# Narrower running-maximum tiles with two buffers per MX bank, and the softmax shift transpose moved from PJ into spare columns of the score banks

A Trainium2 kernel in raw Bass, reviewed for correctness before it was run.

## The reference

~~~python
import numpy as np
import jax
import jax.numpy as jnp
def _softmax(x, axis=-1):
    return jax.nn.softmax(x, axis=axis)
def _gelu(x):
    return jax.nn.gelu(x, approximate=True)
def _silu(x):
    return jax.nn.silu(x)
def _sigmoid(x):
    return jax.nn.sigmoid(x)
def _layernorm(x, axis=-1, eps=1e-5):
    m = jnp.mean(x, axis=axis, keepdims=True)
    v = jnp.var(x, axis=axis, keepdims=True)
    return (x - m) / jnp.sqrt(v + eps)
def _scatter_add(tgt, idx, src, axis=0):
    return tgt.at[idx].add(src)
def _segment_sum(src, seg, n):
    return jax.ops.segment_sum(src, seg, n)
kernel_name = 'mk_conv_preact_d1_conv_nchw512_015b0d'
def setup_inputs(seed: int = 0):
    np.random.seed(seed)
    _w = jnp.asarray
    def _rec_inputs():
        import jax
        import jax.numpy as jnp
        _gk = jax.random.key(seed)
        x = -0.0001732 + 1 * jax.random.normal(jax.random.fold_in(_gk, 1), (4, 512, 48, 48), jnp.float32)
        return x
    x = _rec_inputs()
    def _L0_conv_setup():
        import jax, jax.numpy as jnp
        import numpy as np
        HEADS = 8
        key = jax.random.key(seed)
        ks = jax.random.split(key, 6)
        b, c, w, h = (4, 512, 48, 48)
        qc, vc = (512, 512)
        s = 1.0 / np.sqrt(c)
        return {'x': jax.random.normal(ks[0], (b, c, w, h), dtype=jnp.float32), 'Wq': jax.random.normal(ks[1], (qc, c), dtype=jnp.float32) * s, 'Wk': jax.random.normal(ks[2], (qc, c), dtype=jnp.float32) * s, 'Wv': jax.random.normal(ks[3], (vc, c), dtype=jnp.float32) * s, 'Wsc': jax.random.normal(ks[4], (vc, c), dtype=jnp.float32) * s, 'gamma': jax.random.normal(ks[5], (1, vc, 1, 1), dtype=jnp.float32)}
    _L0_conv_all = _L0_conv_setup()
    _L0_conv_in = {k: v for k, v in _L0_conv_all.items() if k in ('Wq', 'Wk', 'Wv', 'Wsc', 'gamma', )}
    del _L0_conv_all
    return {
        "x": x,
        "L0_conv_Wq": _L0_conv_in["Wq"],
        "L0_conv_Wk": _L0_conv_in["Wk"],
        "L0_conv_Wv": _L0_conv_in["Wv"],
        "L0_conv_Wsc": _L0_conv_in["Wsc"],
        "L0_conv_gamma": _L0_conv_in["gamma"],
    }
def reference(x, L0_conv_Wq, L0_conv_Wk, L0_conv_Wv, L0_conv_Wsc, L0_conv_gamma):
    import jax
    import jax.numpy as jnp
    def _L0_conv_ref(x, Wq, Wk, Wv, Wsc, gamma):
        import jax, jax.numpy as jnp
        import numpy as np
        HEADS = 8
        b, c, w, h = x.shape
        n = w * h
        dq = Wq.shape[0] // HEADS
        dv = Wv.shape[0] // HEADS
        q = jnp.einsum('bchw,oc->bohw', x, Wq).reshape(b, HEADS, dq, n)
        k = jnp.einsum('bchw,oc->bohw', x, Wk).reshape(b, HEADS, dq, n)
        v = jnp.einsum('bchw,oc->bohw', x, Wv).reshape(b, HEADS, dv, n)
        attn = jax.nn.softmax(jnp.einsum('bhdn,bhdm->bhnm', q, k), axis=-1)
        out = jnp.einsum('bhnm,bhdm->bnhd', attn, v)
        out = out.reshape(b, w, h, HEADS * dv).transpose(0, 3, 1, 2)
        sc = jnp.einsum('bchw,oc->bohw', x, Wsc)
        return gamma * out + sc
    def _gn(v, G=32, eps=1e-5):
        B_, C_, H_, W_ = v.shape
        g = v.reshape(B_, G, C_ // G, H_, W_)
        m = jnp.mean(g, axis=(2, 3, 4), keepdims=True)
        s = jnp.var(g, axis=(2, 3, 4), keepdims=True)
        return ((g - m) / jnp.sqrt(s + eps)).reshape(v.shape)
    def _ln_c(v, eps=1e-6):
        m = jnp.mean(v, axis=1, keepdims=True)
        s = jnp.var(v, axis=1, keepdims=True)
        return (v - m) / jnp.sqrt(s + eps)
    def _ln_t(v, eps=1e-5):
        m = jnp.mean(v, axis=-1, keepdims=True)
        s = jnp.var(v, axis=-1, keepdims=True)
        return (v - m) / jnp.sqrt(s + eps)
    def _to_tokens(v):
        B_, C_, H_, W_ = v.shape
        return v.reshape(B_, C_, H_ * W_).transpose(0, 2, 1)
    def _from_tokens(t, like):
        B_, C_, H_, W_ = like.shape
        return t.transpose(0, 2, 1).reshape(B_, C_, H_, W_)
    x = x + _L0_conv_ref(_gn(x), L0_conv_Wq, L0_conv_Wk, L0_conv_Wv, L0_conv_Wsc, L0_conv_gamma)
    return x
_drawn_inputs = setup_inputs
def setup_inputs(seed=0):
    import zlib
    import numpy as np
    out = dict(_drawn_inputs(seed))
    spreads = {}
    factors = {}
    for name, (base, spread) in spreads.items():
        noise = np.random.default_rng([zlib.crc32(name.encode()), seed]).standard_normal(out[name].shape)
        drawn = base * np.exp(spread * noise) if base else spread * noise
        out[name] = jnp.asarray(drawn.astype(out[name].dtype))
    for name, factor in factors.items():
        out[name] = (out[name] * factor).astype(out[name].dtype)
    return out
~~~

## The kernel before

This version passed the check below.

~~~python
from contextlib import ExitStack
import concourse.bass as bass
from concourse import mybir
F32 = mybir.dt.float32
F16 = mybir.dt.float16
BF16 = mybir.dt.bfloat16
ALU = mybir.AluOpType
ACT = mybir.ActivationFunctionType
AX = mybir.AxisListType
P = 128
BATCH, C, N = 4, 512, 48 * 48
HEADS = 8
D = C // HEADS
CT = C // P
PAIRS = HEADS // 2
CH = 384
NCH = N // CH
QT = CH // P
MT = N // P
KT = N // CH
V1 = 2 * D + 1
AW = D + 1
OW = AW + 1
PB = 4
GROUP = C // 32
EPS = 1e-5
WS = 64.0
QS = 8.0
ONE = 256.0
SS = QS * QS
SHARE = 320
BLOCKS = BATCH * PAIRS
CHUNKS = BLOCKS * NCH
DS = MT // 2
STEPS = CHUNKS * MT
TOPS = CHUNKS * MT
LEAD = MT + 4
KH, DH, DL, QH, QL = range(5)
AHEAD = (("k", 0), ("k", 1), ("k", 2), ("k", 3), ("k", 4), ("k", 5), ("q", 0), ("v", 0), ("v", 1),
         ("v", 2), ("v", 3), ("v", 4), ("v", 5), ("q", 1), ("q", 2), ("q", 3), ("q", 4), ("q", 5))
FIRST = tuple(("k", c) for c in range(NCH)) + (("q", 0),)
BESIDE = (("q", 1), ("v", 0), ("v", 1), ("v", 2), ("v", 3), ("v", 4), ("v", 5), ("q", 2), ("q", 3),
          ("q", 4), ("q", 5))
def slot_unit(n, m):
    if m == DS - 1:
        return None
    if m < 2:
        return ("sc", n)
    g, c = divmod(n, NCH)
    if g + 1 == BLOCKS:
        return None
    kind, part = AHEAD[3 * c + m // 2 - 1]
    return (kind, g + 1, part)
def root_unit(n, m):
    g, c = divmod(n, NCH)
    if m == 0 and g % PAIRS == 0 and g // PAIRS + 1 < BATCH and c in (3, 4):
        return ("r", g // PAIRS + 1, c - 3)
    return None
def units():
    out = [("r", 0, 0), ("r", 0, 1)]
    out += [(kind, 0, c) for kind, c in FIRST + BESIDE]
    out.append(("c", 0))
    for n in range(CHUNKS):
        for m in range(DS):
            if root_unit(n, m):
                out.append(root_unit(n, m))
            if m == DS - 1 and n + 1 < CHUNKS:
                out.append(("c", n + 1))
            if m % 2 == 1 and slot_unit(n, m):
                out.append(slot_unit(n, m))
            if m == DS - 1 and n:
                out.append(("f", n - 1))
    out.append(("f", CHUNKS - 1))
    return out
UNITS = units()
PLACE = {u: i for i, u in enumerate(UNITS)}
BY_ACT = ("k", "c")
LEFT = {}
for _u in UNITS:
    LEFT[_u] = 1 + sum(1 for x in LEFT if (x[0] in BY_ACT) == (_u[0] in BY_ACT))
UPPER = {u: i + 1 for i, u in enumerate(u for u in UNITS if u[0] in "qv")}
KCOUNT = {u: i + 1 for i, u in enumerate(u for u in UNITS if u[0] == "k")}
OPENING = 2 + len(FIRST) + len(BESIDE) + 1
def build(nc, x, wq, wk, wv, wsc, gamma, out):
    ctx = ExitStack()
    with ctx:
        def sb(name, shape, dt):
            return ctx.enter_context(nc.sbuf_tensor(name, shape, dt))
        def sem(name):
            return ctx.enter_context(nc.semaphore(name))
        QK = sb("QK", [P, 2, 5, N], F16)
        V = sb("V", [P, 2, MT, 2 * V1], F16)
        X = sb("X", [P, 2, 2, CT, N], F16)
        WT = sb("WT", [P, 4, 2, CT, C], F16)
        PE32 = sb("PE32", [P, PB, 2 * CH], F32)
        PLO = sb("PLO", [P, PB, 2 * CH], F16)
        KF = sb("KF", [P, (MT + 2) * P], F32)
        DF = sb("DF", [P, CH], F32)
        xr = sb("xr", [P, 3, CH], F32)
        attn = sb("attn", [P, 2, CH], F32)
        Oe = sb("Oe", [P, 2, QT, AW], F32)
        gx = sb("gx", [P, CT, CH], F32)
        CR = sb("CR", [P, CH], F16)
        ones = sb("ones", [P, P], F16)
        c16 = sb("c16", [P, QT, P], F16)
        identf = sb("identf", [P, P], F32)
        identh = sb("identh", [P, P], F16)
        gmat = sb("gmat", [P, P], F32)
        mx3 = sb("mx3", [P, 2, 2, MT], F32)
        cmx = sb("cmx", [P, 2, QT], F32)
        rc = sb("rc", [P, 2, QT, 1], F32)
        stat = sb("stat", [P, CT, NCH * 6], F32)
        mv = sb("mv", [P, CT, 2], F32)
        gam = sb("gam", [P, PAIRS], F32)
        gn = sb("gn", [P, 11, CT], F32)
        gn_mean, gn_dev, gn_sq, gn_var, gn_ve, gn_root, gn_r, gn_a, gn_b, gn_rstd, gn_bias = (
            gn[:, i, :] for i in range(11))
        SL = [ctx.enter_context(nc.psum_tensor(f"SL{i}", [P, 2, 512], F32)) for i in range(2)]
        MX = ctx.enter_context(nc.psum_tensor("MX", [P, 2, 512], F32))
        OB = ctx.enter_context(nc.psum_tensor("OB", [P, 512], F32))
        PJ = ctx.enter_context(nc.psum_tensor("PJ", [P, 512], F32))
        SLB = [SL[i][:, h, :] for i in range(2) for h in range(2)]
        wnat = QK[:, :, :, :].rearrange("p a i n -> p (a i n)").bitcast(F32)[:, 0:4 * CT * C].rearrange(
            "p (w t c) -> p w t c", w=4, t=CT)
        first = X[:, 1, :, :, :].rearrange("p a t n -> p (a t n)").bitcast(F32).rearrange(
            "p (c t n) -> p c t n", c=NCH, t=CT)
        def bank(u):
            i = PLACE[u]
            if i < 2 or i >= OPENING - 1:
                return PJ
            return (PJ, *SLB)[(i - 2) % 5]
        def same_bank_before(u):
            i = PLACE[u]
            if i == 0:
                return None
            if i < 2 or i >= OPENING:
                return UNITS[i - 1]
            if i == OPENING - 1:
                return UNITS[max(k for k in range(i) if bank(UNITS[k]) is PJ)]
            if i - 2 == 0:
                return UNITS[1]
            return UNITS[i - 5] if i - 5 >= 2 else None
        s_const = sem("s_const")
        s_wld = [sem(f"s_wld{i}") for i in range(4)]
        s_gam = sem("s_gam")
        s_cc0 = sem("s_cc0")
        s_w = sem("s_w")
        s_wh = sem("s_wh")
        s_wf = sem("s_wf")
        s_x0 = [sem(f"s_x0{i}") for i in range(NCH)]
        s_pj = sem("s_pj")
        s_pja = sem("s_pja")
        s_pjd = sem("s_pjd")
        s_upper = sem("s_upper")
        s_kf = sem("s_kf")
        s_df = sem("s_df")
        s_dh = sem("s_dh")
        s_dk = sem("s_dk")
        s_mx = sem("s_mx")
        s_mxf = sem("s_mxf")
        s_cc = sem("s_cc")
        s_score = sem("s_score")
        s_exp = sem("s_exp")
        s_rest = sem("s_rest")
        s_restp = sem("s_restp")
        s_av = sem("s_av")
        s_oe = sem("s_oe")
        s_rc = sem("s_rc")
        s_wt = sem("s_wt")
        s_y = sem("s_y")
        s_fo = sem("s_fo")
        s_ld = [sem(f"s_ld{i}") for i in range(3)]
        s_st = [sem(f"s_st{i}") for i in range(3)]
        s_gx = sem("s_gx")
        s_gst = sem("s_gst")
        s_gt = sem("s_gt")
        s_gh = sem("s_gh")
        s_gl = sem("s_gl")
        s_gno = sem("s_gno")
        s_gv = sem("s_gv")
        s_gn = sem("s_gn")
        s_gn0 = sem("s_gn0")
        s_gs = sem("s_gs")
        s_rstd = sem("s_rstd")
        block = ctx.enter_context(nc.Block())
        def rows_of(n):
            g, c = divmod(n, NCH)
            b, j = divmod(g, PAIRS)
            return slice(b * C + j * P, b * C + (j + 1) * P), slice(c * CH, (c + 1) * CH)
        def stats_part(n, m):
            g, c = divmod(n, NCH)
            if g % PAIRS or g // PAIRS + 1 == BATCH or c > 2 or m == 4:
                return None
            return (g // PAIRS, 2 * c + (m > 4), m - 5 * (m > 4))
        def norm_part(n, m, late):
            g, c = divmod(n, NCH)
            if g % PAIRS != 1 or g // PAIRS + 1 == BATCH or not 0 <= m - late < CT:
                return None
            return (g // PAIRS, c, m - late)
        @block.sync
        def _(sp):
            def load_piece(b, p):
                rows = x[b * C:(b + 1) * C, :].rearrange("(t p) n -> p t n", p=P)
                sp.dma_start(gx[:, :, :], rows[:, :, p * CH:(p + 1) * CH]).then_inc(s_gx, 16)
            def load_x(n):
                rows, cols = rows_of(n)
                if n >= 3:
                    sp.wait_ge(s_st[n % 3], 16 * (n // 3))
                sp.dma_start(xr[:, n % 3, :], x[rows, cols]).then_inc(s_ld[n % 3], 16)
            def store(n):
                rows, cols = rows_of(n)
                sp.wait_ge(s_fo, n + 1)
                sp.dma_start(out[rows, cols], xr[:, n % 3, :]).then_inc(s_st[n % 3], 16)
            rows = x[0:C, :].rearrange("(t p) n -> p t n", p=P)
            for c in range(NCH):
                sp.dma_start(first[:, c, :, :], rows[:, :, c * CH:(c + 1) * CH]).then_inc(s_x0[c], 16)
                if c in (1, 3, 4, 5):
                    w = (1, 3, 4, 5).index(c)
                    src = (wk, wq, wv, wsc)[w].rearrange("(t p) c -> p t c", p=P)
                    sp.dma_start(wnat[:, w, :, :], src).then_inc(s_wld[w], 16)
            for j in range(PAIRS):
                sp.dma_start(gam[:, j:j + 1], gamma[j * P:(j + 1) * P].rearrange("(p o) -> p o", o=1)
                             ).then_inc(s_gam, 16)
            load_x(0)
            for n in range(CHUNKS):
                g, c = divmod(n, NCH)
                b, j = divmod(g, PAIRS)
                if n >= 2:
                    store(n - 2)
                if n + 1 < CHUNKS:
                    load_x(n + 1)
                if j == 0 and b + 1 < BATCH and c < 3:
                    for p in (2 * c, 2 * c + 1):
                        if p:
                            sp.wait_ge(s_gst, NCH * (b + 1) + p)
                        elif b:
                            sp.wait_ge(s_gno, NCH * b)
                        load_piece(b + 1, p)
                if j == 1 and b + 1 < BATCH:
                    if c:
                        sp.wait_ge(s_gno, NCH * b + c)
                    else:
                        sp.wait_ge(s_gst, NCH * (b + 2))
                    load_piece(b + 1, c)
            store(CHUNKS - 2)
            store(CHUNKS - 1)
            for s in range(3):
                sp.wait_ge(s_st[s], 16 * (CHUNKS // 3))
        @block.tensor
        def _(pe):
            PARTS3 = [(0, 0), (0, 1), (1, 0)]
            WEIGHT = {"k": 0, "q": 1, "sc": 3}
            def left(u):
                if u[0] in BY_ACT:
                    pe.wait_ge(s_pja, LEFT[u])
                else:
                    pe.wait_ge(s_pjd, LEFT[u])
            def project(u, lo=0, hi=2):
                kind, dst = u[0], bank(u)
                if kind == "sc":
                    g, c = divmod(u[1], NCH)
                else:
                    g, c = u[1], u[2]
                b, j = divmod(g, PAIRS)
                if lo == 0:
                    if same_bank_before(u):
                        left(same_bank_before(u))
                    if b == 0 and PLACE[u] < OPENING:
                        pe.wait_ge(s_gl, NCH if kind == "v" else c + 1)
                    if b and j == 0 and kind == "k":
                        pe.wait_ge(s_gno, NCH * b)
                terms = [(wp, p, t) for t in range(CT) for wp, p in PARTS3]
                if kind == "v":
                    work = [(i, *x) for i in range(QT) for x in terms]
                else:
                    work = [(0, *x) for x in terms]
                half = len(work) // 2
                for i, wp, p, t in work[lo * half:hi * half]:
                    edge = dict(start=(wp, p, t) == terms[0], stop=(wp, p, t) == terms[-1])
                    if kind == "v":
                        m = c * QT + i
                        last = pe.matmul(dst[:, i * P:(i + 1) * P], X[:, b % 2, p, t, m * P:(m + 1) * P],
                                         WT[:, 2, wp, t, j * P:(j + 1) * P], **edge)
                    else:
                        last = pe.matmul(dst[:, 0:CH], WT[:, WEIGHT[kind], wp, t, j * P:(j + 1) * P],
                                         X[:, b % 2, p, t, c * CH:(c + 1) * CH], **edge)
                if hi == 2:
                    last.then_inc(s_pj, 1)
            def root(u):
                left(same_bank_before(u)) if same_bank_before(u) else None
                pe.wait_ge(s_gv, 3 * u[1] + 1 + u[2])
                pe.matmul(PJ[:, 0:CT], gmat[:, :], gn_var if u[2] else mv[:, :, 0], start=True,
                          stop=True).then_inc(s_pj, 1)
            def shift_rows(n):
                u = ("c", n)
                left(same_bank_before(u))
                pe.wait_ge(s_cc, 3 * n + 3)
                for i in range(QT):
                    last = pe.matmul(PJ[:, i * P:(i + 1) * P], c16[:, i, :], identh[:, :], start=True, stop=True)
                last.then_inc(s_pj, 1)
            def turn(n):
                u = ("f", n)
                left(same_bank_before(u))
                pe.wait_ge(s_wt, n + 1)
                for i in range(QT):
                    last = pe.transpose(PJ[:, i * P:(i + 1) * P], attn[:, n % 2, i * P:(i + 1) * P], identf[:, :])
                last.then_inc(s_pj, 1)
            def top(U):
                n, k = divmod(U, MT)
                g, c = divmod(n, NCH)
                i, t = divmod(k, KT)
                if k == 0:
                    left(("q", g, c))
                    left(("k", g, NCH - 1))
                if U:
                    pe.wait_ge(s_mxf, U)
                for h in range(2):
                    r = slice(h * D, (h + 1) * D)
                    last = pe.matmul(MX[:, h, 0:CH], QK[r, g % 2, QH, c * CH + i * P:c * CH + (i + 1) * P],
                                     QK[r, g % 2, KH, t * CH:(t + 1) * CH], start=True, stop=True)
                last.then_inc(s_mx, 1)
            def score(n, k):
                g, c = divmod(n, NCH)
                s = n * MT + k
                if s >= 2:
                    pe.wait_ge(s_exp, s - 1)
                else:
                    for u in UNITS[OPENING - 6:OPENING - 1]:
                        left(u)
                if k == 0:
                    pe.wait_ge(s_pja, LEFT["c", n])
                    pe.wait_ge(s_dk, KCOUNT["k", g, NCH - 1])
                q = slice(c * CH, (c + 1) * CH)
                keys = slice(k * P, (k + 1) * P)
                if k < 2:
                    for h in range(2):
                        r = slice(h * D, (h + 1) * D)
                        pe.matmul(SL[k % 2][:, h, 0:CH], ones[r, :], CR[r, :], start=True, stop=False,
                                  skip_group_check=True)
                for a, b in ((DH, QH), (DL, QH), (DH, QL)):
                    for h in range(2):
                        r = slice(h * D, (h + 1) * D)
                        last = pe.matmul(SL[k % 2][:, h, 0:CH], QK[r, g % 2, a, keys], QK[r, g % 2, b, q],
                                         start=False, stop=a == DH and b == QL, skip_group_check=True)
                last.then_inc(s_score, 1)
            def weigh(s):
                n, k = divmod(s, MT)
                g = n // NCH
                if k == 0:
                    if n:
                        pe.wait_ge(s_oe, n)
                    left(("v", g, NCH - 1))
                pe.wait_ge(s_rest, s + 1)
                pe.wait_ge(s_restp, s + 1)
                for h in range(2):
                    for i in range(QT):
                        p0 = h * CH + i * P
                        acc = OB[:, (h * QT + i) * OW:(h * QT + i) * OW + AW]
                        upper = PE32[:, s % PB, p0:p0 + P].bitcast(BF16)[:, 1:2 * P:2]
                        v = V[:, g % 2, k, h * V1:(h + 1) * V1]
                        pe.matmul(acc, upper, v[:, D:V1], start=k == 0 and h == 0 and i == 0, stop=False,
                                  skip_group_check=True)
                        pe.matmul(acc[:, 0:D], upper, v[:, 0:D], start=False, stop=False, skip_group_check=True)
                        last = pe.matmul(acc, PLO[:, s % PB, p0:p0 + P], v[:, D:V1], start=False,
                                         stop=k == MT - 1 and h == 1 and i == QT - 1, skip_group_check=True)
                last.then_inc(s_av, 1)
            pe.wait_ge(s_const, 3)
            for w in range(4):
                pe.wait_ge(s_wld[w], 16)
                for t in range(CT):
                    n = w * CT + t
                    if n >= 4:
                        pe.wait_ge(s_wf, n - 3)
                    for o in range(CT):
                        last = pe.transpose(SLB[n % 4][:, o * P:(o + 1) * P], wnat[:, w, o, t * P:(t + 1) * P],
                                            identf[:, :])
                    last.then_inc(s_w, 1)
            root(("r", 0, 0))
            root(("r", 0, 1))
            pe.wait_ge(s_wf, 16)
            for kind, c in FIRST:
                project((kind, 0, c))
            for i, (kind, c) in enumerate(BESIDE):
                project((kind, 0, c))
                top(2 * i)
                top(2 * i + 1)
            pe.wait_ge(s_const, 8)
            shift_rows(0)
            for n in range(CHUNKS):
                for m in range(DS):
                    s = n * MT + 2 * m
                    U = s + LEAD
                    if U < TOPS:
                        top(U)
                    score(n, 2 * m)
                    score(n, 2 * m + 1)
                    if U < TOPS:
                        top(U + 1)
                    if root_unit(n, m):
                        root(root_unit(n, m))
                    if m == DS - 1 and n + 1 < CHUNKS:
                        shift_rows(n + 1)
                    if s:
                        weigh(s - 2)
                        weigh(s - 1)
                    if slot_unit(n, m):
                        project(slot_unit(n, m), m % 2, m % 2 + 1)
                    if m == DS - 1 and n:
                        turn(n - 1)
            weigh(STEPS - 2)
            weigh(STEPS - 1)
            turn(CHUNKS - 1)
        @block.scalar
        def _(act):
            def keys_diff_upper(u):
                g, c = u[1], u[2]
                act.wait_ge(s_df, KCOUNT[u])
                act.activation(QK[:, g % 2, DH, c * CH:(c + 1) * CH], DF[:, :], ACT.Copy).then_inc(s_dh, 1)
            def leave(u):
                kind = u[0]
                if kind not in "kqv":
                    return
                g, c = u[1], u[2]
                src = bank(u)[:, 0:CH]
                act.wait_ge(s_pj, PLACE[u] + 1)
                if kind == "k":
                    act.activation(KF[:, 2 * P + c * CH:2 * P + (c + 1) * CH], src, ACT.Copy,
                                   scale=QS / WS).then_inc(s_kf, 1)
                    act.activation(QK[:, g % 2, KH, c * CH:(c + 1) * CH], src, ACT.Copy,
                                   scale=QS / WS).then_inc(s_pja, 1)
                if kind == "q":
                    act.activation(QK[:, g % 2, QH, c * CH:(c + 1) * CH], src, ACT.Copy,
                                   scale=QS / WS).then_inc(s_upper, 1)
                if kind == "v":
                    vv = V[:, g % 2, c * QT:(c + 1) * QT, :].rearrange("p a (h x) -> p a h x", x=V1)
                    act.activation(vv[:, :, :, D:2 * D], src.rearrange("p (a h d) -> p a h d", a=QT, h=2),
                                   ACT.Copy, scale=QS / WS).then_inc(s_upper, 1)
            def shift_rows(n):
                act.wait_ge(s_pj, PLACE["c", n] + 1)
                act.activation(CR[:, :], PJ[:, 0:CH], ACT.Copy).then_inc(s_pja, 1)
            def exps(s):
                act.wait_ge(s_score, s + 1)
                if s >= PB:
                    act.wait_ge(s_av, s - PB + 1)
                act.activation(PE32[:, s % PB, :].rearrange("p (h n) -> p h n", h=2), SL[s % 2][:, :, 0:CH],
                               ACT.Exp, scale=1.0 / SS).then_inc(s_exp, 1)
            def evacuate(n):
                act.wait_ge(s_av, (n + 1) * MT)
                if n:
                    act.wait_ge(s_wt, n)
                act.activation(Oe[:, :, :, :], OB[:, 0:2 * QT * OW].rearrange(
                    "p (h i x) -> p h i x", h=2, x=OW)[:, :, :, 0:AW], ACT.Copy).then_inc(s_oe, 1)
            for n in range(16):
                act.wait_ge(s_w, n + 1)
                act.activation(WT[:, (0, 1, 2, 3)[n // CT], 0, n % CT, :], SLB[n % 4][:, :], ACT.Copy,
                               scale=WS).then_inc(s_wh, 1)
            act.wait_ge(s_gv, 3)
            act.activation(gn_root, gn_ve, ACT.Sqrt).then_inc(s_gs, 1)
            for c in range(NCH):
                act.wait_ge(s_gt, c + 1)
                act.activation(X[:, 0, 0, :, c * CH:(c + 1) * CH], first[:, c, :, :], ACT.Copy).then_inc(s_gh, 1)
            for i, (kind, c) in enumerate(FIRST + BESIDE):
                leave((kind, 0, c))
                if 0 < i <= NCH:
                    keys_diff_upper(("k", 0, i - 1))
            shift_rows(0)
            for n in range(CHUNKS):
                for m in range(DS):
                    s = n * MT + 2 * m
                    before = slot_unit(n, m - 1) if m and m % 2 == 0 else None
                    if before:
                        leave(before)
                    exps(s)
                    if m == DS - 1 and n + 1 < CHUNKS:
                        shift_rows(n + 1)
                    exps(s + 1)
                    if m == 0 and n:
                        evacuate(n - 1)
                    M = n * DS + m - 2
                    if M >= 0:
                        done = slot_unit(M // DS, M % DS) if M % DS % 2 == 1 else None
                        if done and done[0] == "k":
                            keys_diff_upper(done)
                    if m == 1 and root_unit(n, 0) and root_unit(n, 0)[2] == 1:
                        b = root_unit(n, 0)[1]
                        act.wait_ge(s_gv, 3 * b + 3)
                        act.activation(gn_root, gn_ve, ACT.Sqrt).then_inc(s_gs, 1)
                    if norm_part(n, m, 0):
                        b, c, t = norm_part(n, m, 0)
                        if t == 0:
                            act.wait_ge(s_rstd, b + 2)
                            act.wait_ge(s_gx, 16 * (2 * NCH * b + NCH + c + 1))
                        act.activation(gx[:, t, :], gx[:, t, :], ACT.Identity, bias=gn_bias[:, t:t + 1],
                                       scale=gn_rstd[:, t:t + 1]).then_inc(s_gt, 1)
                    if norm_part(n, m, 1):
                        b, c, t = norm_part(n, m, 1)
                        act.wait_ge(s_gt, NCH + CT * (NCH * b + c) + t + 1)
                        act.activation(X[:, (b + 1) % 2, 0, t, c * CH:(c + 1) * CH], gx[:, t, :],
                                       ACT.Copy).then_inc(s_gh, 1)
            evacuate(CHUNKS - 1)
        @block.vector
        def _(dve):
            def leave(u):
                kind = u[0]
                if kind in ("k", "c"):
                    return
                src = bank(u)[:, 0:CH]
                if kind == "q":
                    g, c = u[1], u[2]
                    dve.wait_ge(s_upper, UPPER[u])
                    nc.vector.scalar_tensor_tensor(
                        out=QK[:, g % 2, QL, c * CH:(c + 1) * CH], in0=src, scalar=QS / WS,
                        in1=QK[:, g % 2, QH, c * CH:(c + 1) * CH], op0=ALU.mult, op1=ALU.subtract
                        ).then_inc(s_pjd, 1)
                if kind == "v":
                    g, c = u[1], u[2]
                    dve.wait_ge(s_upper, UPPER[u])
                    vv = V[:, g % 2, c * QT:(c + 1) * QT, :].rearrange("p a (h x) -> p a h x", x=V1)
                    nc.vector.scalar_tensor_tensor(
                        out=vv[:, :, :, 0:D], in0=src.rearrange("p (a h d) -> p a h d", a=QT, h=2),
                        scalar=QS / WS, in1=vv[:, :, :, D:2 * D], op0=ALU.mult, op1=ALU.subtract
                        ).then_inc(s_pjd, 1)
                if kind == "sc":
                    n = u[1]
                    dve.wait_ge(s_ld[n % 3], 16 * (n // 3 + 1))
                    dve.wait_ge(s_pj, PLACE[u] + 1)
                    nc.vector.scalar_tensor_tensor(
                        out=xr[:, n % 3, :], in0=src, scalar=1.0 / WS, in1=xr[:, n % 3, :],
                        op0=ALU.mult, op1=ALU.add).then_inc(s_pjd, 1)
                if kind == "f":
                    n = u[1]
                    j = n // NCH % PAIRS
                    dve.wait_ge(s_pjd, LEFT["sc", n])
                    dve.wait_ge(s_pj, PLACE[u] + 1)
                    nc.vector.scalar_tensor_tensor(
                        out=xr[:, n % 3, :], in0=src, scalar=gam[:, j:j + 1], in1=xr[:, n % 3, :],
                        op0=ALU.mult, op1=ALU.add).then_inc(s_fo, 1)
                    dve.wait_ge(s_fo, n + 1)
                    dve.sem_inc(s_pjd, 1)
            def top(U):
                n, k = divmod(U, MT)
                dve.wait_ge(s_mx, U + 1)
                nc.vector.tensor_reduce(mx3[:, n % 2, :, k], MX[:, :, 0:CH], AX.X, ALU.max).then_inc(s_mxf, 1)
            def shift_parts(n):
                dve.wait_ge(s_mxf, (n + 1) * MT)
                nc.vector.tensor_reduce(cmx[:, :, :], mx3[:, n % 2, :, :].rearrange("p h (i t) -> p h i t", t=KT),
                                        AX.X, ALU.max).then_inc(s_cc, 1)
                dve.wait_ge(s_cc, 3 * n + 1)
                cm = cmx[:, :, :].rearrange("p h i -> p i h")
                upper, lower = c16[:, :, 0:D + 1:D], c16[:, :, 1:D + 2:D]
                nc.vector.tensor_scalar(upper, cm, -1.0 / ONE, None, ALU.mult).then_inc(s_cc, 1)
                dve.wait_ge(s_cc, 3 * n + 2)
                nc.vector.scalar_tensor_tensor(out=lower, in0=cm, scalar=-1.0 / ONE, in1=upper,
                                               op0=ALU.mult, op1=ALU.subtract).then_inc(s_cc, 1)
            def split(s):
                dve.wait_ge(s_exp, s + 1)
                nc.vector.tensor_tensor(PLO[:, s % PB, 0:SHARE], PE32[:, s % PB, 0:SHARE],
                                        PE32[:, s % PB, 0:SHARE].bitcast(BF16)[:, 1:2 * SHARE:2],
                                        ALU.subtract).then_inc(s_rest, 1)
            def invert(n):
                dve.wait_ge(s_oe, n + 1)
                if n:
                    dve.wait_ge(s_wt, n)
                nc.vector.reciprocal(rc[:, :, :, :], Oe[:, :, :, D:AW]).then_inc(s_rc, 1)
            def aggregate():
                for t in range(CT):
                    last = nc.vector.bn_aggr(mv[:, t, :], stat[:, t, :])
                last.then_inc(s_gv, 1)
            steps = [0]
            def link(ins):
                steps[0] = steps[0] + 1
                ins.then_inc(s_gn, 1)
                dve.wait_ge(s_gn, steps[0])
            def root_mean(b):
                u = ("r", b, 0)
                dve.wait_ge(s_pj, PLACE[u] + 1)
                link(nc.vector.tensor_copy(gn_mean, PJ[:, 0:CT]))
                dve.sem_inc(s_pjd, 1)
                link(nc.vector.tensor_tensor(gn_dev, mv[:, :, 0], gn_mean, ALU.subtract))
                link(nc.vector.tensor_tensor(gn_sq, gn_dev, gn_dev, ALU.mult))
                nc.vector.tensor_tensor(gn_var, gn_sq, mv[:, :, 1], ALU.add).then_inc(s_gv, 1)
            def root_var(b):
                u = ("r", b, 1)
                dve.wait_ge(s_pj, PLACE[u] + 1)
                nc.vector.tensor_scalar(gn_ve, PJ[:, 0:CT], EPS, None, ALU.add).then_inc(s_gv, 1)
                dve.wait_ge(s_gv, 3 * b + 3)
                dve.sem_inc(s_pjd, 1)
            def root_scale(b):
                dve.wait_ge(s_gs, b + 1)
                link(nc.vector.reciprocal(gn_r, gn_root))
                link(nc.vector.tensor_tensor(gn_a, gn_r, gn_r, ALU.mult))
                link(nc.vector.tensor_tensor(gn_b, gn_a, gn_ve, ALU.mult))
                link(nc.vector.tensor_scalar(gn_a, gn_b, -0.5, 1.5, ALU.mult, ALU.add))
                link(nc.vector.tensor_tensor(gn_rstd, gn_r, gn_a, ALU.mult))
                link(nc.vector.tensor_tensor(gn_b, gn_mean, gn_rstd, ALU.mult))
                nc.vector.tensor_scalar(gn_bias, gn_b, -1.0, None, ALU.mult).then_inc(s_rstd, 1)
                dve.wait_ge(s_rstd, b + 1)
            def weights(lo, hi):
                for n in range(lo, hi):
                    dve.wait_ge(s_wh, n + 1)
                    nc.vector.scalar_tensor_tensor(
                        out=WT[:, n // CT, 1, n % CT, :], in0=SLB[n % 4][:, :], scalar=WS,
                        in1=WT[:, n // CT, 0, n % CT, :], op0=ALU.mult, op1=ALU.subtract).then_inc(s_wf, 1)
            nc.vector.memset(gn[:, :, :], 0.0).then_inc(s_gn0, 1)
            for c in range(NCH):
                dve.wait_ge(s_x0[c], 16)
                for t in range(CT):
                    last = nc.vector.bn_stats(stat[:, t, c * 6:c * 6 + 6], first[:, c, t, :])
                last.then_inc(s_gst, 1)
                if c == 3:
                    weights(0, 4)
                if c == 4:
                    weights(4, 8)
            dve.wait_ge(s_gn0, 1)
            dve.wait_ge(s_gst, NCH)
            aggregate()
            weights(8, 12)
            root_mean(0)
            weights(12, 16)
            root_var(0)
            root_scale(0)
            def scale(c):
                for t in range(CT):
                    last = nc.vector.tensor_scalar(
                        first[:, c, t, :], first[:, c, t, :], gn_mean[:, t:t + 1],
                        gn_rstd[:, t:t + 1], ALU.subtract, ALU.mult)
                last.then_inc(s_gt, 1)
            def lower(c):
                dve.wait_ge(s_gh, c + 1)
                nc.vector.tensor_tensor(X[:, 0, 1, :, c * CH:(c + 1) * CH], first[:, c, :, :],
                                        X[:, 0, 0, :, c * CH:(c + 1) * CH], ALU.subtract).then_inc(s_gl, 1)
            scale(0)
            for c in range(1, NCH):
                scale(c)
                lower(c - 1)
            lower(NCH - 1)
            dve.wait_ge(s_gam, 16 * PAIRS)
            nc.vector.tensor_scalar(gam[:, :], gam[:, :], 1.0 / QS, None, ALU.mult).then_inc(s_gam, 1)
            dve.wait_ge(s_gam, 16 * PAIRS + 1)
            for kind, c in FIRST:
                leave((kind, 0, c))
            for i, (kind, c) in enumerate(BESIDE):
                leave((kind, 0, c))
                top(2 * i)
                top(2 * i + 1)
                if 2 * i + 2 == MT:
                    dve.wait_ge(s_const, 7)
                    shift_parts(0)
            for n in range(CHUNKS):
                for m in range(DS):
                    s = n * MT + 2 * m
                    U = s + LEAD
                    if m == 7 and n + 1 < CHUNKS:
                        shift_parts(n + 1)
                    if U < TOPS:
                        top(U)
                    if s:
                        split(s - 1)
                    if m == 3 and root_unit(n, 0) and root_unit(n, 0)[2] == 1:
                        root_scale(root_unit(n, 0)[1])
                    if m and m % 2 == 0 and slot_unit(n, m - 1):
                        leave(slot_unit(n, m - 1))
                    if m == 0 and n >= 2:
                        leave(("f", n - 2))
                    if m == 1 and n:
                        invert(n - 1)
                    if U < TOPS:
                        top(U + 1)
                    if root_unit(n, m):
                        b, part = root_unit(n, m)[1:]
                        if part == 0:
                            root_mean(b)
                        else:
                            root_var(b)
                    split(s)
                    if stats_part(n, m):
                        b, p, t = stats_part(n, m)
                        if t == 0:
                            dve.wait_ge(s_gx, 16 * (2 * NCH * b + p + 1))
                        one = nc.vector.bn_stats(stat[:, t, p * 6:p * 6 + 6], gx[:, t, :])
                        if t == CT - 1:
                            one.then_inc(s_gst, 1)
                            if p == NCH - 1:
                                dve.wait_ge(s_gst, NCH * (b + 2))
                                aggregate()
            split(STEPS - 1)
            leave(("f", CHUNKS - 2))
            invert(CHUNKS - 1)
            leave(("f", CHUNKS - 1))
        @block.gpsimd
        def _(pool):
            def keys_diff(u):
                c = u[2]
                pool.wait_ge(s_kf, KCOUNT[u])
                if KCOUNT[u] > 1:
                    pool.wait_ge(s_dk, KCOUNT[u] - 1)
                nc.gpsimd.tensor_tensor(DF[:, :], KF[:, 2 * P + c * CH:2 * P + (c + 1) * CH],
                                        KF[:, c * CH:(c + 1) * CH], ALU.subtract).then_inc(s_df, 1)
            def keys_diff_lower(u):
                g, c = u[1], u[2]
                pool.wait_ge(s_dh, KCOUNT[u])
                nc.gpsimd.tensor_tensor(QK[:, g % 2, DL, c * CH:(c + 1) * CH], DF[:, :],
                                        QK[:, g % 2, DH, c * CH:(c + 1) * CH], ALU.subtract).then_inc(s_dk, 1)
            def divide(n):
                pool.wait_ge(s_rc, n + 1)
                if n >= 2:
                    pool.wait_ge(s_pj, PLACE["f", n - 2] + 1)
                nc.gpsimd.tensor_tensor(
                    attn[:, n % 2, :].rearrange("p (i h d) -> p h i d", h=2, d=D), Oe[:, :, :, 0:D],
                    rc[:, :, :, :].to_broadcast([P, 2, QT, D]), ALU.mult).then_inc(s_wt, 1)
            def split(s):
                pool.wait_ge(s_exp, s + 1)
                nc.gpsimd.tensor_tensor(PLO[:, s % PB, SHARE:], PE32[:, s % PB, SHARE:],
                                        PE32[:, s % PB, SHARE:].bitcast(BF16)[:, 1:2 * (2 * CH - SHARE):2],
                                        ALU.subtract).then_inc(s_restp, 1)
            nc.gpsimd.memset(identf[:, :], 0.0).then_inc(s_cc0, 1)
            nc.gpsimd.memset(identh[:, :], 0.0).then_inc(s_cc0, 1)
            nc.gpsimd.memset(gmat[:, :], 1.0 / GROUP).then_inc(s_cc0, 1)
            pool.wait_ge(s_cc0, 3)
            for mat in (identf, identh):
                nc.gpsimd.affine_select(out=mat[:, :], in_=mat[:, :], compare_op=ALU.not_equal, fill=1.0,
                                        base=0, pattern=[[-1, P]], channel_multiplier=1).then_inc(s_const, 1)
            gm = gmat[:, :].rearrange("p (g i) -> p g i", i=GROUP)
            nc.gpsimd.affine_select(out=gm, in_=gm, compare_op=ALU.is_ge, fill=0.0, base=0,
                                    pattern=[[-GROUP, P // GROUP], [0, GROUP]], channel_multiplier=1
                                    ).then_inc(s_cc0, 1)
            pool.wait_ge(s_cc0, 4)
            nc.gpsimd.affine_select(out=gm, in_=gm, compare_op=ALU.is_ge, fill=0.0, base=GROUP - 1,
                                    pattern=[[GROUP, P // GROUP], [0, GROUP]], channel_multiplier=-1
                                    ).then_inc(s_const, 1)
            nc.gpsimd.memset(V[:, :, :, :].rearrange("p b a (h x) -> p (b a h) x", x=V1)[:, :, 2 * D:V1],
                             1.0).then_inc(s_const, 1)
            nc.gpsimd.memset(KF[:, 0:2 * P], 0.0).then_inc(s_const, 1)
            nc.gpsimd.memset(Oe[:, :, :, :], 0.0).then_inc(s_const, 1)
            nc.gpsimd.memset(c16[:, :, :], 0.0).then_inc(s_const, 1)
            nc.gpsimd.memset(ones[:, :], ONE).then_inc(s_const, 1)
            pool.wait_ge(s_const, 8)
            for c in range(NCH):
                keys_diff(("k", 0, c))
                keys_diff_lower(("k", 0, c))
            for n in range(CHUNKS):
                for m in range(DS):
                    s = n * MT + 2 * m
                    if m == 2 and n:
                        divide(n - 1)
                    M = n * DS + m
                    for late, do in ((2, keys_diff), (3, keys_diff_lower)):
                        if M >= late:
                            mm = (M - late) % DS
                            done = slot_unit((M - late) // DS, mm) if mm % 2 == 1 else None
                            if done and done[0] == "k":
                                do(done)
                    if norm_part(n, m, 3):
                        b, c, t = norm_part(n, m, 3)
                        pool.wait_ge(s_gh, NCH + CT * (NCH * b + c) + t + 1)
                        one = nc.gpsimd.tensor_tensor(
                            X[:, (b + 1) % 2, 1, t, c * CH:(c + 1) * CH], gx[:, t, :],
                            X[:, (b + 1) % 2, 0, t, c * CH:(c + 1) * CH], ALU.subtract)
                        if t == CT - 1:
                            one.then_inc(s_gno, 1)
                    split(s)
                    split(s + 1)
            divide(CHUNKS - 1)
def kernel(x, L0_conv_Wq, L0_conv_Wk, L0_conv_Wv, L0_conv_Wsc, L0_conv_gamma):
    import numpy as np
    import concourse.bacc as bacc
    from concourse.bass_utils import run_bass_kernel_spmd
    nc = bacc.Bacc("TRN2", target_bir_lowering=False, num_devices=1, dynamic_dma_scratch_size=1024)
    arrays = {
        "x": np.ascontiguousarray(x).reshape(BATCH * C, N),
        "wq": np.ascontiguousarray(L0_conv_Wq),
        "wk": np.ascontiguousarray(L0_conv_Wk),
        "wv": np.ascontiguousarray(L0_conv_Wv),
        "wsc": np.ascontiguousarray(L0_conv_Wsc),
        "gamma": np.ascontiguousarray(L0_conv_gamma).reshape(C),
    }
    args = [nc.dram_tensor(k, a.shape, F32, kind="ExternalInput").ap() for k, a in arrays.items()]
    out = nc.dram_tensor("out", (BATCH * C, N), F32, kind="ExternalOutput").ap()
    build(nc, *args, out)
    r = run_bass_kernel_spmd(nc, [arrays], core_ids=[0])
    return r.results[0]["out"].reshape(np.shape(x))
~~~

## The change

The change cuts each row-maximum product from 384 to 256 keys, so that two results fit side by side in each head's MX bank. TensorE can then fill one half while VectorE reduces the other. It also takes the shift transpose out of the PJ unit queue and puts it in columns 384 to 511 of the score banks, which scores never use. The new semaphores `s_cp` and `s_cr` carry that hand-off, so the shift no longer competes with projections for PJ.

~~~diff
--- before.py
+++ after.py
@@ -16,9 +16,11 @@
 CH = 384
 NCH = N // CH
 QT = CH // P
 MT = N // P
-KT = N // CH
+KW = 256
+KT = N // KW
+TOP = QT * KT
 V1 = 2 * D + 1
 AW = D + 1
 OW = AW + 1
 PB = 4
@@ -32,10 +34,11 @@
 BLOCKS = BATCH * PAIRS
 CHUNKS = BLOCKS * NCH
 DS = MT // 2
 STEPS = CHUNKS * MT
-TOPS = CHUNKS * MT
-LEAD = MT + 4
+TOPS = CHUNKS * TOP
+AHEAD_TOPS = TOP // DS
+LEAD = TOP + 2 * AHEAD_TOPS
 KH, DH, DL, QH, QL = range(5)
 AHEAD = (("k", 0), ("k", 1), ("k", 2), ("k", 3), ("k", 4), ("k", 5), ("q", 0), ("v", 0), ("v", 1),
          ("v", 2), ("v", 3), ("v", 4), ("v", 5), ("q", 1), ("q", 2), ("q", 3), ("q", 4), ("q", 5))
 FIRST = tuple(("k", c) for c in range(NCH)) + (("q", 0),)
@@ -58,30 +61,27 @@
     return None
 def units():
     out = [("r", 0, 0), ("r", 0, 1)]
     out += [(kind, 0, c) for kind, c in FIRST + BESIDE]
-    out.append(("c", 0))
     for n in range(CHUNKS):
         for m in range(DS):
             if root_unit(n, m):
                 out.append(root_unit(n, m))
-            if m == DS - 1 and n + 1 < CHUNKS:
-                out.append(("c", n + 1))
             if m % 2 == 1 and slot_unit(n, m):
                 out.append(slot_unit(n, m))
             if m == DS - 1 and n:
                 out.append(("f", n - 1))
     out.append(("f", CHUNKS - 1))
     return out
 UNITS = units()
 PLACE = {u: i for i, u in enumerate(UNITS)}
-BY_ACT = ("k", "c")
+BY_ACT = ("k",)
 LEFT = {}
 for _u in UNITS:
     LEFT[_u] = 1 + sum(1 for x in LEFT if (x[0] in BY_ACT) == (_u[0] in BY_ACT))
 UPPER = {u: i + 1 for i, u in enumerate(u for u in UNITS if u[0] in "qv")}
 KCOUNT = {u: i + 1 for i, u in enumerate(u for u in UNITS if u[0] == "k")}
-OPENING = 2 + len(FIRST) + len(BESIDE) + 1
+OPENING = 2 + len(FIRST) + len(BESIDE)
 def build(nc, x, wq, wk, wv, wsc, gamma, out):
     ctx = ExitStack()
     with ctx:
         def sb(name, shape, dt):
@@ -105,38 +105,39 @@
         c16 = sb("c16", [P, QT, P], F16)
         identf = sb("identf", [P, P], F32)
         identh = sb("identh", [P, P], F16)
         gmat = sb("gmat", [P, P], F32)
-        mx3 = sb("mx3", [P, 2, 2, MT], F32)
+        mx3 = sb("mx3", [P, 2, 2, TOP], F32)
         cmx = sb("cmx", [P, 2, QT], F32)
         rc = sb("rc", [P, 2, QT, 1], F32)
         stat = sb("stat", [P, CT, NCH * 6], F32)
         mv = sb("mv", [P, CT, 2], F32)
         gam = sb("gam", [P, PAIRS], F32)
         gn = sb("gn", [P, 11, CT], F32)
         gn_mean, gn_dev, gn_sq, gn_var, gn_ve, gn_root, gn_r, gn_a, gn_b, gn_rstd, gn_bias = (
             gn[:, i, :] for i in range(11))
-        SL = [ctx.enter_context(nc.psum_tensor(f"SL{i}", [P, 2, 512], F32)) for i in range(2)]
+        SLS = ctx.enter_context(nc.psum_tensor("SL", [P, 4, 512], F32))
         MX = ctx.enter_context(nc.psum_tensor("MX", [P, 2, 512], F32))
         OB = ctx.enter_context(nc.psum_tensor("OB", [P, 512], F32))
         PJ = ctx.enter_context(nc.psum_tensor("PJ", [P, 512], F32))
-        SLB = [SL[i][:, h, :] for i in range(2) for h in range(2)]
+        SL = [SLS[:, 2 * i:2 * i + 2, :] for i in range(2)]
+        SLB = [SLS[:, i, :] for i in range(4)]
         wnat = QK[:, :, :, :].rearrange("p a i n -> p (a i n)").bitcast(F32)[:, 0:4 * CT * C].rearrange(
             "p (w t c) -> p w t c", w=4, t=CT)
         first = X[:, 1, :, :, :].rearrange("p a t n -> p (a t n)").bitcast(F32).rearrange(
             "p (c t n) -> p c t n", c=NCH, t=CT)
         def bank(u):
             i = PLACE[u]
-            if i < 2 or i >= OPENING - 1:
+            if i < 2 or i >= OPENING:
                 return PJ
             return (PJ, *SLB)[(i - 2) % 5]
         def same_bank_before(u):
             i = PLACE[u]
             if i == 0:
                 return None
-            if i < 2 or i >= OPENING:
+            if i < 2 or i > OPENING:
                 return UNITS[i - 1]
-            if i == OPENING - 1:
+            if i == OPENING:
                 return UNITS[max(k for k in range(i) if bank(UNITS[k]) is PJ)]
             if i - 2 == 0:
                 return UNITS[1]
             return UNITS[i - 5] if i - 5 >= 2 else None
@@ -158,8 +159,10 @@
         s_dk = sem("s_dk")
         s_mx = sem("s_mx")
         s_mxf = sem("s_mxf")
         s_cc = sem("s_cc")
+        s_cp = sem("s_cp")
+        s_cr = sem("s_cr")
         s_score = sem("s_score")
         s_exp = sem("s_exp")
         s_rest = sem("s_rest")
         s_restp = sem("s_restp")
@@ -291,45 +294,41 @@
                 pe.wait_ge(s_gv, 3 * u[1] + 1 + u[2])
                 pe.matmul(PJ[:, 0:CT], gmat[:, :], gn_var if u[2] else mv[:, :, 0], start=True,
                           stop=True).then_inc(s_pj, 1)
             def shift_rows(n):
-                u = ("c", n)
-                left(same_bank_before(u))
                 pe.wait_ge(s_cc, 3 * n + 3)
                 for i in range(QT):
-                    last = pe.matmul(PJ[:, i * P:(i + 1) * P], c16[:, i, :], identh[:, :], start=True, stop=True)
-                last.then_inc(s_pj, 1)
+                    last = pe.matmul(SLS[:, i, CH:CH + P], c16[:, i, :], identh[:, :], start=True, stop=True)
+                last.then_inc(s_cp, 1)
             def turn(n):
                 u = ("f", n)
                 left(same_bank_before(u))
                 pe.wait_ge(s_wt, n + 1)
                 for i in range(QT):
                     last = pe.transpose(PJ[:, i * P:(i + 1) * P], attn[:, n % 2, i * P:(i + 1) * P], identf[:, :])
                 last.then_inc(s_pj, 1)
             def top(U):
-                n, k = divmod(U, MT)
+                n, k = divmod(U, TOP)
                 g, c = divmod(n, NCH)
                 i, t = divmod(k, KT)
                 if k == 0:
                     left(("q", g, c))
                     left(("k", g, NCH - 1))
-                if U:
-                    pe.wait_ge(s_mxf, U)
+                if U >= 2:
+                    pe.wait_ge(s_mxf, U - 1)
                 for h in range(2):
                     r = slice(h * D, (h + 1) * D)
-                    last = pe.matmul(MX[:, h, 0:CH], QK[r, g % 2, QH, c * CH + i * P:c * CH + (i + 1) * P],
-                                     QK[r, g % 2, KH, t * CH:(t + 1) * CH], start=True, stop=True)
+                    last = pe.matmul(MX[:, h, U % 2 * KW:(U % 2 + 1) * KW],
+                                     QK[r, g % 2, QH, c * CH + i * P:c * CH + (i + 1) * P],
+                                     QK[r, g % 2, KH, t * KW:(t + 1) * KW], start=True, stop=True)
                 last.then_inc(s_mx, 1)
             def score(n, k):
                 g, c = divmod(n, NCH)
                 s = n * MT + k
                 if s >= 2:
                     pe.wait_ge(s_exp, s - 1)
-                else:
-                    for u in UNITS[OPENING - 6:OPENING - 1]:
-                        left(u)
                 if k == 0:
-                    pe.wait_ge(s_pja, LEFT["c", n])
+                    pe.wait_ge(s_cr, n + 1)
                     pe.wait_ge(s_dk, KCOUNT["k", g, NCH - 1])
                 q = slice(c * CH, (c + 1) * CH)
                 keys = slice(k * P, (k + 1) * P)
                 if k < 2:
@@ -381,22 +380,25 @@
             for kind, c in FIRST:
                 project((kind, 0, c))
             for i, (kind, c) in enumerate(BESIDE):
                 project((kind, 0, c))
-                top(2 * i)
-                top(2 * i + 1)
+                for U in range(AHEAD_TOPS * i, AHEAD_TOPS * (i + 1)):
+                    top(U)
             pe.wait_ge(s_const, 8)
+            for u in UNITS[OPENING - 5:OPENING]:
+                left(u)
             shift_rows(0)
             for n in range(CHUNKS):
                 for m in range(DS):
                     s = n * MT + 2 * m
-                    U = s + LEAD
+                    U = AHEAD_TOPS * (n * DS + m) + LEAD
                     if U < TOPS:
                         top(U)
+                        top(U + 1)
                     score(n, 2 * m)
                     score(n, 2 * m + 1)
                     if U < TOPS:
-                        top(U + 1)
+                        top(U + 2)
                     if root_unit(n, m):
                         root(root_unit(n, m))
                     if m == DS - 1 and n + 1 < CHUNKS:
                         shift_rows(n + 1)
@@ -435,10 +437,11 @@
                     vv = V[:, g % 2, c * QT:(c + 1) * QT, :].rearrange("p a (h x) -> p a h x", x=V1)
                     act.activation(vv[:, :, :, D:2 * D], src.rearrange("p (a h d) -> p a h d", a=QT, h=2),
                                    ACT.Copy, scale=QS / WS).then_inc(s_upper, 1)
             def shift_rows(n):
-                act.wait_ge(s_pj, PLACE["c", n] + 1)
-                act.activation(CR[:, :], PJ[:, 0:CH], ACT.Copy).then_inc(s_pja, 1)
+                act.wait_ge(s_cp, n + 1)
+                act.activation(CR[:, :].rearrange("p (i n) -> p i n", i=QT), SLS[:, 0:QT, CH:CH + P],
+                               ACT.Copy).then_inc(s_cr, 1)
             def exps(s):
                 act.wait_ge(s_score, s + 1)
                 if s >= PB:
                     act.wait_ge(s_av, s - PB + 1)
@@ -501,9 +504,9 @@
         @block.vector
         def _(dve):
             def leave(u):
                 kind = u[0]
-                if kind in ("k", "c"):
+                if kind == "k":
                     return
                 src = bank(u)[:, 0:CH]
                 if kind == "q":
                     g, c = u[1], u[2]
@@ -537,13 +540,14 @@
                         op0=ALU.mult, op1=ALU.add).then_inc(s_fo, 1)
                     dve.wait_ge(s_fo, n + 1)
                     dve.sem_inc(s_pjd, 1)
             def top(U):
-                n, k = divmod(U, MT)
+                n, k = divmod(U, TOP)
                 dve.wait_ge(s_mx, U + 1)
-                nc.vector.tensor_reduce(mx3[:, n % 2, :, k], MX[:, :, 0:CH], AX.X, ALU.max).then_inc(s_mxf, 1)
+                nc.vector.tensor_reduce(mx3[:, n % 2, :, k], MX[:, :, U % 2 * KW:(U % 2 + 1) * KW], AX.X,
+                                        ALU.max).then_inc(s_mxf, 1)
             def shift_parts(n):
-                dve.wait_ge(s_mxf, (n + 1) * MT)
+                dve.wait_ge(s_mxf, (n + 1) * TOP)
                 nc.vector.tensor_reduce(cmx[:, :, :], mx3[:, n % 2, :, :].rearrange("p h (i t) -> p h i t", t=KT),
                                         AX.X, ALU.max).then_inc(s_cc, 1)
                 dve.wait_ge(s_cc, 3 * n + 1)
                 cm = cmx[:, :, :].rearrange("p h i -> p i h")
@@ -640,23 +644,25 @@
             for kind, c in FIRST:
                 leave((kind, 0, c))
             for i, (kind, c) in enumerate(BESIDE):
                 leave((kind, 0, c))
-                top(2 * i)
-                top(2 * i + 1)
-                if 2 * i + 2 == MT:
+                for U in range(AHEAD_TOPS * i, AHEAD_TOPS * (i + 1)):
+                    top(U)
+                if AHEAD_TOPS * (i + 1) == TOP:
                     dve.wait_ge(s_const, 7)
                     shift_parts(0)
             for n in range(CHUNKS):
                 for m in range(DS):
                     s = n * MT + 2 * m
-                    U = s + LEAD
+                    U = AHEAD_TOPS * (n * DS + m) + LEAD
                     if m == 7 and n + 1 < CHUNKS:
                         shift_parts(n + 1)
                     if U < TOPS:
                         top(U)
                     if s:
                         split(s - 1)
+                    if U < TOPS:
+                        top(U + 1)
                     if m == 3 and root_unit(n, 0) and root_unit(n, 0)[2] == 1:
                         root_scale(root_unit(n, 0)[1])
                     if m and m % 2 == 0 and slot_unit(n, m - 1):
                         leave(slot_unit(n, m - 1))
@@ -664,9 +670,9 @@
                         leave(("f", n - 2))
                     if m == 1 and n:
                         invert(n - 1)
                     if U < TOPS:
-                        top(U + 1)
+                        top(U + 2)
                     if root_unit(n, m):
                         b, part = root_unit(n, m)[1:]
                         if part == 0:
                             root_mean(b)
~~~

## The check

The check is the build for the chip, then a run in the instruction-level simulator with its race detector on. The run must end, and the outputs must be finite and agree with the reference within bounds. The ways it can end:

A. it passes
B. a data race: two accesses to the same memory (SBUF, PSUM or DRAM) that nothing orders, a PSUM bank conflict among them
C. a semaphore race: a wait that different increments can meet, or an increment or clear that is not ordered with a wait and can change what the wait sees
D. deadlock or hang: instructions wait on each other for ever, whether the build finds the cycle, the simulator stops, or the run times out
E. NaN or inf turns up in an output or on the way
F. wrong values: finite, but they differ from the reference by more than the check allows
G. a read of memory that was never written or still holds another tile's data, or an access out of bounds
H. the build refuses the kernel: no space, an operand or instruction that the hardware rules do not allow, or a check of the builder such as low-precision accumulation
I. the chip stops the program with an error

## The review, before the run

**Counts.** `KW=256` gives `KT=9`, `TOP=27`, `AHEAD_TOPS=3`, `LEAD=33` and `TOPS=2592`.
- The opening issues 11 × 3 = 33 tops, which equals `LEAD`.
- At (n, m) the main loop issues 27(n+1)+3m+6 and the next two. Chunk n+1 ends at m=6, and chunk n+2 starts at m=7, as before.
- `shift_parts(n+1)` at m=7 waits for `s_mxf` ≥ 27(n+2), which VectorE has already issued. `shift_parts(0)` fires at i=8.
- `U` is a multiple of 3, so `U+2` stays below `TOPS`.

**Unit tables.** Without "c", `OPENING` is 20 and the main loop starts with ("sc", 0). Its PJ predecessor is place 17, because (17−2)%5 = 0. `UNITS[15:20]` covers the last user of all five opening banks, and those waits now precede `shift_rows(0)`. `s_pj` and `s_pja` lose their "c" increments together with the table entries. Safe.

**Deadlock.** `top(U+2)` on TensorE needs VectorE's `top(U)`, which sits early in the same trip. `top(U+1)` needs the last top of the previous trip. Of TensorE's work, the leaves, inversions and splits ahead of that one depend only on what is earlier. ScalarE's `shift_rows(n+1)` sits between the two exps of m=8. It needs TensorE's shift, which needs `s_cc` from m=7 and scores that wait only for earlier exps. No cycle.

**CR, c16, mx3.** The `CR` rewrite follows `s_cp`, after the old scores in TensorE order. `score` waits for `s_cr` ≥ n+1. `c16` is rewritten only after VectorE has seen later `s_mx` counts. `mx3` alternates by chunk, and its reads are waited for through `s_cc`. Safe.

**Written-bits.** `shift_rows` starts groups in banks that hold incremental scores. However, it comes after `score(n, 17)`, and the next scores k=0 and k=1 start afresh with `start=True`. Clearing bits keeps the data, so ScalarE can still read scores. The MX matmuls are single start/stop groups. Safe.

**Shapes and values.** 9 × 256 = 2304 covers every key. `(i t)` splits 27 into 3 × 9. The 256-column outputs stay inside one bank. The copy into `CR` is [128, 3, 128] on both sides. No unwritten bytes are read.

**MX, the least trusted place.** `MX[:, h, :]` is 512 fp32, exactly one 2 KiB bank. Both buffers, columns 0–255 and 256–511, therefore lie in the same bank and on all four quadrants.

The wait changed from `pe.wait_ge(s_mxf, U)` to `if U >= 2: pe.wait_ge(s_mxf, U - 1)`. `top(1)` thus has no wait on VectorE's reduction of `top(0)`. In general, TensorE writes half U%2 while VectorE may be reading the other half for U−1. Bytes are ordered, since U−2 is finished, but the bank is not.

The Trainium skill's PSUM page says that two engines on one bank and quadrant collide even at disjoint columns, and that guarding must be by bank. The old wait serialised that bank fully. The overlap is the purpose of the change, so it will really happen: VectorE reduces 2 × 256 elements while the next matmuls have no reason to wait.

**SLS, the same pattern.** At m=8, `shift_rows(n+1)` writes `SLS[:, i, CH:CH + P]` for i=0..2, waiting only for `s_cc`. ScalarE may still be in `exps` for step 16, reading `SLS[:, 0:2, 0:CH]`. Nothing makes TensorE wait for that exp, so banks 0 and 1 are shared without order. Bank 2 is safe, because the exp of step 17 follows ScalarE's own `shift_rows`.

The earlier kernel has no such sharing: in PJ, OB, SL and MX every bank changes engine through a semaphore. Its pass therefore does not show that column separation is accepted. If the detector compares bytes only, nothing else found here fails.

Chances: A 24%, B 68%, C 1%, D 2%, E 1%, F 2%, G 1%, H 1%, I 0%.

Forecast: B

## The result

The version failed with a data race.

~~~text
PsumBankConflict: PSUM bank conflict (core 0): DVE READ(MX) and the earlier PE WRITE(MX) both use PSUM bank 4, partitions 0-31, and nothing orders them: the earlier instruction is PE instruction #165 and engine DVE is only synchronized with PE instructions through #164. Two engines may not access one 2048-byte PSUM bank within the same 32-partition quadrant at the same time, reads included and whether or not their bytes overlap (here partitions 0-127 on PE and 0-127 on DVE): the bank is one single-ported RAM per partition and the hardware does not arbitrate. On trn2 the NEFF runs to completion and NRT reports TRAINIUM_NC_ERROR_TYPE_PSUM_COLLISION (NRT_EXEC_COMPLETED_WITH_ERR, code 1004), a colliding read can return corrupted data and a colliding Activation or DVE write is mostly dropped; measured for every pairing of a PE write, an Activation read or write and a DVE read or write in one block, clean across quadrants and across banks. Order the two with a semaphore wait, or put them on different banks. (neuron-cc's scheduler fences such pairs, in a pass concourse does not run; Tile serializes the accesses to each PSUM bank.)
Prior Instruction I-722 :  PE Matmult out=[dt.float32@MX_set+256:[[1024, 128], [1, 256]]] in=[dt.float16@QK_set+256:[[23040, 64], [1, 256]], dt.float16@QK_set+6912:[[23040, 64], [1, 128]]] start_tensor_calc=True stop_tensor_calc=True tile_size=(64, 128) tile_position=(0, 0) 
Current Instruction I-71185 : DVE TensorReduce wait:S[s_mx]>=1 out=[dt.float32@mx3_set:[[108, 128], [27, 2]]] in=[dt.float32@MX_set:[[1024, 128], [512, 2], [1, 256]]] op=AluOpType.max axis=AxisListType.X  update:S[s_mxf]++1
~~~

## Why

**The fault.** `MX` is `[P, 2, 512]` in fp32, so each head owns 512 × 4 = 2048 bytes per partition, which is exactly one PSUM bank. `SLS` takes four banks before it, so head 0 of `MX` is the bank 4 of the message. The change puts two buffers in that one bank, chosen by `MX[:, h, U % 2 * KW:(U % 2 + 1) * KW]`. It also relaxes the wait from `pe.wait_ge(s_mxf, U)` to `if U >= 2:` with `pe.wait_ge(s_mxf, U - 1)`.

The new wait protects bytes: before TensorE refills half U%2, the reduction of U−2 is done. It does not protect the bank: the reduction of U−1 reads the other half of the same bank, and this wait does not order it with the new write.

**The message, counted out.** These are TensorE's matmuls and transposes in program order.
- The weight loop issues 16 × 4 = 64, and the two roots make 66.
- `FIRST` has seven units of 12 matmuls each, which makes 150.
- The first unit of `BESIDE`, ("q", 1), makes 162.
- `top(0)` is #163 and #164, with `s_mx` raised on #164.
- `top(1)`, head 0, is #165.

The printed operands agree. `MX_set+256` is the second half of head 0. `QK_set+256` is key tile t=1, and `QK_set+6912` is 3 × 2304, the start of `QH`. The VectorE instruction waits for `s_mx` ≥ 1, so it is the reduction of `top(0)`, reading columns 0 to 255 of both heads. That wait orders it behind #164 only. `top(1)` has no `s_mxf` wait at all. The bytes are disjoint, but the bank and quadrants are shared.

From `U = 2` on the `s_mxf` wait leaves the same gap: it covers reductions 0 to U−2, not that of U−1.

**Repair.** None is shown. The smallest for this message is to restore `if U:` with `pe.wait_ge(s_mxf, U)` (not run). That cures the sharing rather than hiding it, because TensorE then enters the bank only after every earlier reduction. It also gives up the overlap that the two halves were for.

A spare bank for a real second buffer does not exist: `SLS` 4, `MX` 2, `OB` 1 and `PJ` 1 make all eight. Indexing banks by U%2 and halves by head would separate the engines. However, it puts the two heads' matmuls, which use partitions 0–63 and 64–127, into one bank. The Trainium skill's PSUM page warns that different row tiles must not write one bank × quadrant at the same time.

**A second place of the same kind.** At m=8 TensorE runs `score(n, 17)`, whose wait covers exps only through step 15 of the chunk. It then runs `shift_rows(n + 1)`, which waits only for `s_cc` and writes `SLS[:, i, CH:CH + P]`. ScalarE's exp of step 16 may still be reading banks 0 and 1. The printed report concerns MX only, so no run shown tests this. By the code, `if n: pe.wait_ge(s_exp, n * MT - 1)` in TensorE's `shift_rows` would order it (not run).

The counts `TOP`, `LEAD` and `AHEAD_TOPS` and the unit table without "c" have no part in the reported conflict. The 256-key tiling has a part only in that it lets two results fit in one bank. Whether the kernel passes with both waits added is not settled.

## On a chip

Yes, harm is to be expected on a chip. The Trainium skill's PSUM page reports a collision error (status 1004) for any two engines on one bank × quadrant at once, disjoint columns included, with colliding reads mostly returning wrong data. The tool's message names the same error and says that a colliding read can return corrupted data; how far a damaged row maximum would move this kernel's output is not shown.

## The review in hindsight

The review was right, in the letter and in the place. The deciding step was to size the buffer: `MX[:, h, :]` is "512 fp32, exactly one 2 KiB bank", so both halves share it. It then read the relaxed wait literally: "`top(1)` thus has no wait on VectorE's reduction of `top(0)`". Those are the two instructions in the report.

It also separated byte order from bank order, which is what keeps the `U - 1` wait from looking sufficient. The remaining doubt, "If the detector compares bytes only", is settled by the message, which says the bytes need not overlap.

Its second finding, `shift_rows` against the exp of step 16, holds by the code, but the report shown does not reach it.

## What to carry to other kernels

When a change splits a PSUM buffer in two so that one engine fills while another drains, compute whether the two halves lie in different 2 KiB banks. Disjoint columns of one bank do not separate engines. A wait relaxed from U to U−1 is right only if buffers U and U−1 are in different banks or quadrants, or another wait orders the two engines' accesses. Apply the same test wherever spare columns of a busy bank are given a new use.
